# A change to a kernel

A Trainium2 kernel in Tile. Each change is traced through the code before it is run; then its result is given, and at the end why.

## The inputs

From the reference program:

~~~python
kernel_name = 'mk_flamingo_gated_d1_seqx_r4_e39b7e'
~~~

The reference program's inputs, by name, type and shape:

~~~text
x: float32 [8, 512, 256]
ctx_1024: float32 [8, 1601, 256]
g_xattn: float32 [1]
g_ffn: float32 [1]
L0_xattn_Wq: float32 [256, 256]
L0_xattn_Wk: float32 [256, 256]
L0_xattn_Wv: float32 [256, 256]
L0_xattn_Wo: float32 [256, 256]
L0_ffn_router_w: float32 [8, 256]
L0_ffn_w1: float32 [8, 256, 1024]
L0_ffn_w2: float32 [8, 1024, 256]
~~~

## The kernel

This version passes the check below.

~~~python
from contextlib import ExitStack
import concourse.bass as bass
import concourse.tile as tile
from concourse import mybir
from concourse._compat import with_exitstack
F32 = mybir.dt.float32
F32R = mybir.dt.float32r
I32 = mybir.dt.int32
U32 = mybir.dt.uint32
AF = mybir.ActivationFunctionType
ALU = mybir.AluOpType
AX = mybir.AxisListType
PS = bass.MemoryType.PSUM
DR = bass.MemoryType.DRAM
N, D, L, H, DH = 512, 256, 1601, 16, 16
E, HID = 8, 1024
NLT = 13
LP = 1602
CH = [(0, 384), (384, 384), (768, 384), (1152, 450)]
AHEAD = 3
BLK = 256
EPS = 1e-5
class Ordered:
    def __init__(self, tc, eng):
        self._tc, self._eng, self._last = tc, eng, None
    def pin(self):
        new, kind = [], self._eng.engine
        for i in reversed(self._tc.nc.cur_bb.bb.instructions):
            if i.engine == kind:
                if i.name == self._last:
                    break
                new.append(i)
            if len(new) > 24:
                break
        dep = mybir.DependencyInfo(mybir.DependencyClass.NoSync, mybir.DependencyReason.DATA)
        for i in reversed(new):
            if self._last is not None:
                self._tc.add_manual_dep(i, self._last, dep, reason="program order")
            self._last = i.name
    def __getattr__(self, name):
        f = getattr(self._eng, name)
        def g(*a, **k):
            r = f(*a, **k)
            self.pin()
            return r
        return g
@with_exitstack
def gated_xattn_moe(ctx: ExitStack, tc, x, ctxT, g1, g2, wqT, wkT, wvT, woT, rwT, w1, w2, cmat, crow, out):
    nc = tc.nc
    pe, ve, ac, po, sp = (Ordered(tc, e) for e in (nc.tensor, nc.vector, nc.scalar, nc.gpsimd, nc.sync))
    B = x.shape[0]
    T = B * N
    CAP = T
    NROW = E * CAP + BLK
    NBLK = (2 * T + E * (BLK - 1)) // BLK
    xnt = nc.dram_tensor("xn_table", (T + 128, D), F32).ap()
    lst = nc.dram_tensor("slot_list", (NROW, 2), I32).ap()
    const = ctx.enter_context(tc.tile_pool(name="const", bufs=1))
    actx = ExitStack()
    w = actx.enter_context(tc.tile_pool(name="w", bufs=1))
    dpool = actx.enter_context(tc.tile_pool(name="dscr", bufs=2, space=DR))
    cpool = actx.enter_context(tc.tile_pool(name="ctx", bufs=2))
    kstp = actx.enter_context(tc.tile_pool(name="kst", bufs=2))
    ktp = actx.enter_context(tc.tile_pool(name="kt", bufs=4))
    xp = actx.enter_context(tc.tile_pool(name="xp", bufs=1))
    sm = actx.enter_context(tc.tile_pool(name="sm", bufs=4))
    ep = actx.enter_context(tc.tile_pool(name="ep", bufs=3))
    sps = actx.enter_context(tc.tile_pool(name="sps", bufs=3, space=PS))
    avp = actx.enter_context(tc.tile_pool(name="avp", bufs=1, space=PS))
    mps = actx.enter_context(tc.tile_pool(name="mps", bufs=1, space=PS))
    XT, CT = {}, {}
    def load_x(b):
        xt = xp.tile([128, 4, D], F32, name=f"x{b}", tag="x")
        sp.dma_start(out=xt, in_=x[b].rearrange("(t p) d -> p t d", p=128))
        XT[b] = xt
    def load_ct(b, c):
        o, n = CH[c]
        ct = cpool.tile([128, 2, 450], F32, name=f"ct{b}_{c}", tag="ct")
        sp.dma_start(out=ct[:, :, 0:n], in_=ctxT[b].rearrange("(k p) l -> p k l", p=128)[:, :, o:o + n])
        CT[b, c] = ct
    ws = {}
    def load_w(nm, src, tmp=None):
        t = xp.tile([128, 2, D], F32, name="w" + nm, tag=tmp) if tmp else w.tile([128, 2, D], F32, name="w" + nm)
        sp.dma_start(out=t, in_=src.rearrange("(k p) f -> p k f", p=128))
        ws[nm] = t
    load_ct(0, 0)
    load_w("k", wkT, "an")
    load_w("v", wvT, "xnT2")
    load_ct(0, 1)
    load_x(0)
    ident = const.tile([128, 128], F32, name="ident")
    sp.dma_start(out=ident, in_=cmat[0])
    load_w("q", wqT)
    upper = const.tile([128, 128], F32, name="upper")
    sp.dma_start(out=upper, in_=cmat[1])
    rows = const.tile([128, 3, 64], F32, name="rows")
    sp.dma_start(out=rows, in_=crow)
    tg = const.tile([128, 2], F32, name="tg")
    sp.dma_start(out=tg[:, 0:1], in_=g1.rearrange("(a b) -> a b", a=1).to_broadcast([128, 1]))
    sp.dma_start(out=tg[:, 1:2], in_=g2.rearrange("(a b) -> a b", a=1).to_broadcast([128, 1]))
    load_w("o", woT)
    rw = w.tile([128, 2, E], F32, name="rw")
    sp.dma_start(out=rw, in_=rwT.rearrange("(k p) e -> p k e", p=128))
    iota8 = rows[:, 0, 0:E]
    ebase = rows[:, 1, 0:E]
    iotab = rows[:, 2, 0:NBLK]
    pidf = rows[:, 0, 63:64]
    mhalf = const.tile([128, 4], F32, name="mhalf")
    po.memset(mhalf, -0.5)
    ones = const.tile([128, 128], F32, name="ones")
    cum = const.tile([128, E], F32, name="cum")
    NV = 3
    qzs, vxs, vps = [], [], []
    for i in range(4):
        t = w.tile([128, 4, N], F32R, name=f"qz{i}")
        qzs.append(t)
    for i in range(2):
        t = w.tile([128, NLT, H, DH + 1], F32, name=f"vx{i}")
        vxs.append(t)
    for i in range(NV):
        t = w.tile([128, 4, 32], F32, name=f"vp{i}")
        vps.append(t)
    def zero_q(i):
        ve.memset(qzs[i].rearrange("p a n -> p (a n)").bitcast(F32), 0.0)
    def setup_rest():
        blank = xp.tile([128, 4, D], F32, name="blank", tag="an")
        z = blank[:, 3, :]
        po.memset(z, 0.0)
        li = blank.rearrange("p a d -> p (a d)")[:, 0:NROW // 64].bitcast(I32).rearrange("p (a c) -> p a c", c=2)
        ve.memset(li.rearrange("p a c -> p (a c)"), 0)
        ve.tensor_scalar(li[:, :, 0], li[:, :, 0], pidf, float(T), ALU.add, ALU.add)
        sp.dma_start(out=lst.rearrange("(a p) c -> p a c", p=128), in_=li)
        sp.dma_start(out=xnt[T:T + 128, :], in_=z)
        sp.dma_start(out=out[T:T + 128, :], in_=z)
    def misc(name):
        t = mps.tile([128, 512], F32, name=name, tag="misc")
        return t
    def ln_stats(src, nm):
        st = sm.tile([128, 4, 6], F32, name="st" + nm, tag="st", bufs=2)
        mv = sm.tile([128, 4, 2], F32, name="mv" + nm, tag="mv", bufs=2)
        for t in range(4):
            ve.bn_stats(st[:, t, :], src[:, t, :])
            ve.bn_aggr(mv[:, t, :], st[:, t, :])
            if t < 3:
                yield "ev", 0.4
        return mv
    def ln_apply(mv, src, dst, nm, gap=1):
        rs = sm.tile([128, 4], F32, name="rs" + nm, tag="rs", bufs=2)
        ng = sm.tile([128, 4], F32, name="nm" + nm, tag="nmn", bufs=2)
        po.tensor_scalar(rs, mv[:, :, 1], EPS, None, ALU.add)
        po.tensor_scalar(ng, mv[:, :, 0], -1.0, None, ALU.mult)
        yield "wait", gap
        po.tensor_tensor(rs, rs, mhalf, ALU.pow)
        for t in range(4):
            yield "wait", gap
            po.tensor_scalar(dst[:, t, :], src[:, t, :], ng[:, t:t + 1], rs[:, t:t + 1], ALU.add, ALU.mult)
        yield "wait", gap
    def transposed(src, dst, nm):
        for k in range(2):
            yield "pe", 0.5
            ps = misc(f"{nm}_{k}")
            for t in range(4):
                pe.transpose(ps[:, 128 * t:128 * t + 128], src[:, t, 128 * k:128 * k + 128], ident)
            yield "ev", 0.6
            ve.tensor_copy(dst[:, k, :], ps)
    class Lane:
        def __init__(self):
            self.q, self.req, self.ready, self.at = [], None, 0, -1
    posts, preps, back = Lane(), Lane(), Lane()
    lock = [None]
    def advance(lane):
        while lane.q:
            try:
                lane.req = next(lane.q[0])
                return
            except StopIteration:
                lane.q.pop(0)
                lane.req = None
    def add(lane, g):
        lane.q.append(g)
        if lane.req is None:
            advance(lane)
    evac_at = [-1]
    def fill(slot, pe_left, ev_left):
        moved = True
        while moved:
            moved = False
            for lane in ([lock[0], back] if lock[0] else [posts, preps, back]):
                if lane.req is None or lane.ready > slot:
                    continue
                kind, c = lane.req
                if kind == "wait":
                    lane.ready = slot + c
                    advance(lane)
                    moved = True
                    break
                if kind == "until":
                    if not c():
                        continue
                    advance(lane)
                    moved = True
                    break
                if kind == "pe" and pe_left >= c and evac_at[0] < slot:
                    pe_left -= c
                    advance(lane)
                    lane.at = slot
                    lock[0] = lane
                    moved = True
                    break
                if kind == "ev" and ev_left > 0 and lane.at < slot:
                    ev_left -= c
                    advance(lane)
                    if lock[0] is lane:
                        lock[0] = None
                        evac_at[0] = slot
                    moved = True
                    break
    open_splits = [0]
    def split_store(src, dst, n, dram):
        po.tensor_scalar(dst[:, 0, 0:n], src[:, 0:n], 1.0, 0.0, ALU.mult, ALU.add)
        yield "wait", 1
        po.tensor_tensor(dst[:, 1, 0:n], src[:, 0:n], dst[:, 0, 0:n].bitcast(F32), ALU.subtract)
        open_splits[0] -= 1
        yield "wait", 2
        sp.dma_start(out=dram, in_=dst[:, :, 0:n].bitcast(F32))
    def stage(b, nm, ps, n, scale, dram):
        if b == 0:
            qs = kstp.tile([128, 2, N], F32R, name="s" + nm, tag="kst")
            if scale == 1.0:
                ac.copy(qs[:, 0, 0:n], ps[:, 0:n])
                ve.tensor_tensor(qs[:, 1, 0:n], ps[:, 0:n], qs[:, 0, 0:n].bitcast(F32), ALU.subtract)
            else:
                ac.activation(qs[:, 0, 0:n], ps[:, 0:n], AF.Copy, scale=scale)
                ve.scalar_tensor_tensor(qs[:, 1, 0:n], ps[:, 0:n], scale, qs[:, 0, 0:n].bitcast(F32), ALU.mult, ALU.subtract)
            sp.dma_start(out=dram, in_=qs[:, :, 0:n].bitcast(F32))
        else:
            qr = kstp.tile([128, N], F32, name="r" + nm, tag="kraw")
            ac.activation(qr[:, 0:n], ps[:, 0:n], AF.Copy, scale=scale)
            qs = kstp.tile([128, 2, N], F32R, name="s" + nm, tag="kst")
            open_splits[0] += 1
            add(back, split_store(qr, qs, n, dram))
    def split_ct(b, c, gap):
        n = CH[c][1]
        ct = CT.pop((b, c))
        cs = cpool.tile([128, 2, 2, 450], F32R, name=f"cs{b}_{c}", tag="cs")
        if not gap:
            ac.copy(cs[:, 0, :, 0:n], ct[:, :, 0:n])
            ve.tensor_tensor(cs[:, 1, :, 0:n], ct[:, :, 0:n], cs[:, 0, :, 0:n].bitcast(F32), ALU.subtract)
        else:
            for k in range(2):
                yield "wait", gap
                po.tensor_scalar(cs[:, 0, k, 0:n], ct[:, k, 0:n], 1.0, 0.0, ALU.mult, ALU.add)
                yield "wait", gap
                po.tensor_tensor(cs[:, 1, k, 0:n], ct[:, k, 0:n], cs[:, 0, k, 0:n].bitcast(F32), ALU.subtract)
        yield "wait", gap
        CS[b, c] = cs
    CS = {}
    KD, QD = {}, {}
    def prep_q(b):
        xt = XT[b]
        yield "ev", 0.4
        mv = yield from ln_stats(xt, f"a{b}")
        yield from ln_apply(mv, xt, xt, f"a{b}", 1 if b else 0)
        xnT = xp.tile([128, 2, N], F32, name=f"xnT{b}", tag="xnT")
        yield from transposed(xt, xnT, f"tp{b}")
        qd = dpool.tile([2, D, N], F32, name=f"qd{b}", tag="qd")
        for m in range(2):
            yield "pe", 0.9
            ps = misc(f"qp{b}_{m}")
            for k in range(2):
                if k:
                    yield "pe", 0.9
                pe.matmul(ps, ws["q"][:, k, 128 * m:128 * m + 128], xnT[:, k, :], start=k == 0, stop=k == 1)
            yield "until", lambda: open_splits[0] < 2
            yield "ev", 0.5
            stage(b, f"q{b}_{m}", ps, N, -1.0 / 16.0, qd[:, 128 * m:128 * m + 128, :].rearrange("a p n -> p a n"))
        QD[b] = qd
    TERMS = ((0, 0), (0, 1), (1, 0))
    def prep_kv(b):
        kds = []
        for m in range(2):
            kd = dpool.tile([2, 128, L], F32, name=f"kd{b}_{m}", tag=f"kd{m}")
            kds.append(kd)
        vx = vxs[b % 2]
        for c, (o, n) in enumerate(CH):
            if b == 0:
                if c + 1 < len(CH) and (b, c + 1) not in CT:
                    load_ct(b, c + 1)
                drain(split_ct(b, c, 0))
            yield "until", lambda: (b, c) in CS
            cs = CS.pop((b, c))
            if b > 0 and c + 1 < len(CH):
                if c + 2 < len(CH):
                    load_ct(b, c + 2)
                add(back, split_ct(b, c + 1, 1))
            for m in range(2):
                yield "pe", 0.95
                ps = misc(f"kp{b}_{c}_{m}")
                i = 0
                for k in range(2):
                    for a, d in TERMS:
                        pe.matmul(ps[:, 0:n], ws["ks"][:, a, k, 128 * m:128 * m + 128], cs[:, d, k, 0:n], start=i == 0, stop=i == 5)
                        i += 1
                yield "until", lambda: open_splits[0] < 2
                yield "ev", 0.4
                w_ = min(n, L - o)
                stage(b, f"k{b}_{c}_{m}", ps, w_, 1.0, kds[m][:, :, o:o + w_].rearrange("a p l -> p a l"))
            lts = list(range(o // 128, (o + n - 2) // 128 + 1))
            for g in range(0, len(lts), 2):
                sub = lts[g:g + 2]
                ps = None
                for u, lt in enumerate(sub):
                    lo, r = 128 * lt - o, min(128, L - 128 * lt)
                    yield "pe", 0.7
                    if ps is None:
                        ps = misc(f"vq{b}_{lt}")
                    i = 0
                    for k in range(2):
                        for a, d in TERMS:
                            pe.matmul(ps[0:r, 256 * u:256 * u + 256], cs[:, d, k, lo:lo + r], ws["vs"][:, a, k, :], start=i == 0, stop=i == 5)
                            i += 1
                rs = [min(128, L - 128 * lt) for lt in sub]
                if len(set(rs)) == 1:
                    groups = [(0, sub[0], len(sub), rs[0])]
                else:
                    groups = [(u, lt, 1, rs[u]) for u, lt in enumerate(sub)]
                for u, lt, q, r in groups:
                    yield "ev", 0.6
                    ve.tensor_copy(vx[0:r, lt:lt + q, :, 0:DH], ps[0:r, 256 * u:256 * (u + q)].rearrange("p (s h d) -> p s h d", s=q, d=DH))
        KD[b, 0], KD[b, 1] = kds
    def prep(b):
        load_x(b)
        load_ct(b, 0)
        load_ct(b, 1)
        yield "wait", 6
        add(back, split_ct(b, 0, 1))
        yield from prep_q(b)
        yield from prep_kv(b)
    KT = {}
    def load_heads(b, hg):
        kt = ktp.tile([128, 2, L], F32R, name=f"kt{b}_{hg}", tag="kt")
        qz = qzs[hg]
        kd, qd = KD[b, hg // 2], QD[b]
        f0 = 64 * (hg % 2)
        for par in range(2):
            for r in range(4):
                p0 = 64 * par + 16 * r
                s = kd[r // 2, f0:f0 + 64, :].rearrange("(p a d) l -> a d p l", p=2, a=2)[par]
                sp.dma_start(out=kt[p0:p0 + 16, :, :].bitcast(F32), in_=s)
                s = qd[r % 2, 64 * hg:64 * hg + 64, :].rearrange("(p a d) n -> a d p n", p=2, a=2)[par]
                sp.dma_start(out=qz[p0:p0 + 16].rearrange("q (p a) n -> q a p n", a=2)[:, par].bitcast(F32), in_=s)
        KT[b, hg] = kt
    AN = {}
    open_av = [0]
    scattered = [False]
    def save_av(b, hg, a):
        avs = sm.tile([128, N], F32, name=f"avs{b}_{hg}", tag="avs", bufs=1)
        ac.copy(avs, a)
        open_av[0] += 1
        return post_hg(b, hg, avs)
    def post_hg(b, hg, avs):
        yield "wait", 1
        if hg == 0:
            an = xp.tile([128, 4, D], F32, name=f"an{b}", tag="an")
            AN[b] = an
        yield "pe", 0.5
        ps = misc(f"avt{b}_{hg}")
        for t in range(4):
            pe.transpose(ps[:, 128 * t:128 * t + 128], avs[:, 128 * t:128 * t + 128], ident)
        open_av[0] -= 1
        v = ps.rearrange("p (t j c) -> p t j c", t=4, j=4)
        yield "ev", 0.6
        rd = sm.tile([128, 4, 4], F32, name=f"rd{b}_{hg}", tag="rd", bufs=2)
        ve.reciprocal(rd, v[:, :, :, DH])
        ve.tensor_tensor(AN[b][:, :, 64 * hg:64 * hg + 64].rearrange("p t (j d) -> p t j d", d=DH), v[:, :, :, 0:DH],
                         rd.unsqueeze(3).to_broadcast([128, 4, 4, DH]), ALU.mult)
        if hg == 3:
            yield "wait", 1
            yield from post(b)
    def post(b):
        an = AN[b]
        x1 = xp.tile([128, 4, D], F32, name=f"x1{b}", tag="x1")
        sp.dma_start(out=x1, in_=x[b].rearrange("(t p) d -> p t d", p=128))
        anT = xp.tile([128, 2, N], F32, name=f"anT{b}", tag="xnT2")
        yield from transposed(an, anT, f"at{b}")
        yield "wait", 1
        for g in range(2):
            ps = None
            for i in range(2):
                t = 2 * g + i
                yield "pe", 0.9
                if ps is None:
                    ps = misc(f"op{b}_{g}")
                for k in range(2):
                    pe.matmul(ps[:, 256 * i:256 * i + 256], anT[:, k, 128 * t:128 * t + 128], ws["o"][:, k, :], start=k == 0, stop=k == 1)
            yield "ev", 0.6
            ve.scalar_tensor_tensor(x1[:, 2 * g:2 * g + 2, :].rearrange("p a d -> p (a d)"), ps, tg[:, 0:1],
                                    x1[:, 2 * g:2 * g + 2, :].rearrange("p a d -> p (a d)"), ALU.mult, ALU.add)
        yield "ev", 0.4
        mv = yield from ln_stats(x1, f"f{b}")
        sp.dma_start(out=out[N * b:N * b + N, :].rearrange("(t p) d -> p t d", p=128), in_=x1)
        xn = xp.tile([128, 4, D], F32, name=f"xm{b}", tag="an")
        yield from ln_apply(mv, x1, xn, f"f{b}")
        sp.dma_start(out=xnt[N * b:N * b + N, :].rearrange("(t p) d -> p t d", p=128), in_=xn)
        xnT = xp.tile([128, 2, N], F32, name=f"xmT{b}", tag="xnT2")
        yield from transposed(xn, xnT, f"xt{b}")
        yield "wait", 1
        yield "pe", 0.9
        ps = misc(f"lg{b}")
        for t in range(4):
            for k in range(2):
                pe.matmul(ps[:, E * t:E * t + E], xnT[:, k, 128 * t:128 * t + 128], rw[:, k, :], start=k == 0, stop=k == 1)
        yield "ev", 0.1
        lg = sm.tile([128, 4, E], F32, name=f"lgs{b}", tag="lg", bufs=1)
        ve.tensor_copy(lg.rearrange("p t e -> p (t e)"), ps[:, 0:4 * E])
        yield "ev", 0.6
        mx = sm.tile([128, 4, 8], F32, name=f"mx{b}", tag="mx", bufs=1)
        ix = sm.tile([128, 4, 8], U32, name=f"ix{b}", tag="ix", bufs=1)
        for t in range(4):
            ve.max(mx[:, t, :], lg[:, t, :])
            ve.max_index(ix[:, t, :], mx[:, t, :], lg[:, t, :])
        ee = sm.tile([128, 4], F32, name=f"ee{b}", tag="ee", bufs=2)
        po.tensor_tensor(ee, mx[:, :, 1], mx[:, :, 0], ALU.subtract)
        yield "ev", 0.4
        ixf = sm.tile([128, 2, 4], F32, name=f"ixf{b}", tag="ixf", bufs=2)
        ve.tensor_copy(ixf, ix[:, :, 0:2].rearrange("p t k -> p k t"))
        oh = sm.tile([128, 2, 4, E], F32, name=f"oh{b}", tag="oh", bufs=1)
        for k in range(2):
            ve.tensor_tensor(oh[:, k], iota8.unsqueeze(1).to_broadcast([128, 4, E]),
                             ixf[:, k, :].unsqueeze(2).to_broadcast([128, 4, E]), ALU.is_equal)
        ac.activation(ee, ee, AF.Exp)
        wt = sm.tile([128, 2, 4], F32, name=f"wt{b}", tag="wt", bufs=2)
        po.tensor_scalar(wt[:, 0, :], ee, 1.0, None, ALU.add)
        ms = sm.tile([128, 4, E], F32, name=f"ms{b}", tag="ms", bufs=1)
        po.tensor_tensor(ms, oh[:, 0], oh[:, 1], ALU.add)
        cs = sm.tile([128, 4, E], F32, name=f"cs{b}", tag="cs", bufs=1)
        for t in range(4):
            po.tensor_copy(cs[:, t, :], cum)
            po.tensor_tensor(cum, cum, ms[:, t, :], ALU.add)
        yield "wait", 2
        yield "pe", 0.9
        ps = misc(f"rk{b}")
        for t in range(4):
            pe.matmul(ps[:, E * t:E * t + E], upper, ms[:, t, :], start=True, stop=False)
            pe.matmul(ps[:, E * t:E * t + E], ones, cs[:, t, :], start=False, stop=True)
        yield "ev", 0.3
        rk = sm.tile([128, 4, E], F32, name=f"rks{b}", tag="rk", bufs=1)
        ve.tensor_tensor(rk, ps[:, 0:4 * E].rearrange("p (t e) -> p t e", e=E), ebase.unsqueeze(1).to_broadcast([128, 4, E]), ALU.add)
        ve.reciprocal(wt[:, 0, :], wt[:, 0, :])
        for k in range(2):
            po.tensor_tensor(oh[:, k], oh[:, k], rk, ALU.mult)
        yield "wait", 1
        yield "ev", 0.3
        df = sm.tile([128, 2, 4], F32, name=f"df{b}", tag="df", bufs=2)
        ve.tensor_reduce(df, oh, AX.X, ALU.add)
        di = sm.tile([128, 8], I32, name=f"di{b}", tag="di", bufs=2)
        ve.tensor_copy(di, df.rearrange("p k t -> p (k t)"))
        po.tensor_tensor(wt[:, 1, :], ee, wt[:, 0, :], ALU.mult)
        en = sm.tile([128, 8, 2], I32, name=f"en{b}", tag="en", bufs=2)
        po.tensor_scalar(en[:, :, 1].bitcast(F32), wt.rearrange("p k t -> p (k t)"), tg[:, 1:2], None, ALU.mult)
        for t in range(4):
            po.tensor_scalar(en[:, t::4, 0], pidf.to_broadcast([128, 2]), float(N * b + 128 * t), None, ALU.add)
        for i in range(8):
            yield "wait", 2
            sc = po.indirect_dma_start(out=lst, out_offset=bass.IndirectOffsetOnAxis(di[:, i:i + 1], 0),
                                       in_=en[:, i, :], in_offset=None, bounds_check=NROW - 1, oob_is_err=False)
            if scattered[0]:
                tc.declare_no_dep(sc.ins, group="slots", reason="every row of the list is written by one scatter")
            tc.add_to_no_dep_group("slots", sc.ins)
            scattered[0] = True
    def drain(g):
        for _ in g:
            pass
    for nm in ("k", "v"):
        t = w.tile([128, 2, 2, D], F32R, name=f"w{nm}s")
        ac.copy(t[:, 0], ws[nm])
        ve.tensor_tensor(t[:, 1], ws[nm], t[:, 0].bitcast(F32), ALU.subtract)
        ws[nm + "s"] = t
    for t in vps:
        po.memset(t.rearrange("p a n -> p (a n)"), 0.0)
    for t in vxs:
        po.memset(t[:, :, :, DH], 1.0)
    po.memset(cum, 0.0)
    po.memset(ones, 1.0)
    ac.activation(tg, tg, AF.Tanh)
    zero_q(0)
    drain(prep_q(0))
    zero_q(1)
    drain(prep_kv(0))
    load_heads(0, 0)
    load_heads(0, 1)
    zero_q(2)
    zero_q(3)
    load_heads(0, 2)
    load_heads(0, 3)
    setup_rest()
    its = [(b, hg, lt) for b in range(B) for hg in range(4) for lt in range(NLT)]
    NP = 2 * len(its)
    S, ET, RC, NM = {}, {}, {}, {}
    av = [None]
    todo = [(b, hg) for b in range(1, B) for hg in range(4)]
    s_done = set()
    def rows_of(lt):
        return min(128, L - 128 * lt)
    def emit_s(p):
        if p >= NP:
            return
        b, hg, lt = its[p // 2]
        pr = p % 2
        r = rows_of(lt)
        s = sps.tile([128, 2, N], F32, name=f"s{p}", tag="s")
        S[p] = s
        for h in range(2):
            pe.matmul(s[0:r, h, :], KT[b, hg][:, pr, 128 * lt:128 * lt + r], qzs[hg][:, 2 * pr + h, :], start=True, stop=True)
        if lt == NLT - 1 and pr == 1:
            s_done.add((b, hg))
    def emit_max(p):
        if p >= NP:
            return
        r = rows_of(its[p // 2][2])
        nm = sm.tile([128, 2], F32, name=f"nm{p}", tag="nm")
        ve.tensor_reduce(nm[0:r], S[p][0:r], AX.X, ALU.min)
        NM[p] = nm
    def emit_av(it):
        b, hg, lt = its[it]
        r = rows_of(lt)
        if lt == 0:
            a = avp.tile([128, N], F32, name=f"av{it}", tag="av")
            av[0] = a
        e = ET.pop(it)
        for j in range(4):
            pe.matmul(av[0][32 * j:32 * j + 32, :], vps[it % NV][0:r, j, :], e[0:r, j, :], start=lt == 0, stop=lt == NLT - 1)
    for p in range(AHEAD):
        emit_s(p)
    emit_max(0)
    emit_max(1)
    ended = None
    for p in range(NP):
        if p % 104 == 104 - AHEAD - 8 and p + 104 < NP:
            q = p
            if preps.req: print("FORCE", p, posts.req, preps.req, len(preps.q))
            while preps.req or back.req:
                fill(q, 9.0, 9.0)
                q += 1
        it, pr = p // 2, p % 2
        b, hg, lt = its[it]
        r = rows_of(lt)
        emit_max(p + 2)
        if pr == 0:
            e = ep.tile([128, 4, N], F32, name=f"e{it}", tag="e")
            ET[it] = e
            rc = sm.tile([128, 4], F32, name=f"rc{it}", tag="rc")
            RC[it] = rc
        s, nm = S.pop(p), NM.pop(p)
        rc = RC[it]
        for h in range(2):
            j = 2 * pr + h
            ac.activation(ET[it][0:r, j, :], s[0:r, h, :], AF.Exp, bias=nm[0:r, h:h + 1], scale=-1.0, accum_out=rc[0:r, j:j + 1])
        if pr == 1:
            ve.reciprocal(rc[0:r], rc[0:r])
            po.tensor_tensor(vps[it % NV][0:r, :, 0:DH + 1], vxs[b % 2][0:r, lt, 4 * hg:4 * hg + 4, :],
                             rc[0:r].unsqueeze(2).to_broadcast([r, 4, DH + 1]), ALU.mult)
        if ended is not None:
            q = p
            while open_av[0]:
                fill(q, 9.0, 9.0)
                q += 1
            add(posts, save_av(*ended))
            ended = None
        emit_s(p + AHEAD)
        if pr == 0 and it > 0:
            emit_av(it - 1)
            if lt == 0:
                ended = (*its[it - 1][:2], av[0])
        if hg == 0 and lt == 1 and pr == 0 and b + 1 < B:
            add(preps, prep(b + 1))
        fill(p, 0.95 if pr == 1 else 0.0, 0.6)
        while todo:
            b2, h2 = todo[0]
            if (b2 > 0 and (b2 - 1, h2) not in s_done) or (b2, h2 // 2) not in KD or b2 not in QD:
                break
            todo.pop(0)
            print("load", p, b2, h2)
            load_heads(b2, h2)
    emit_av(len(its) - 1)
    add(posts, save_av(*its[-1][:2], av[0]))
    p = NP
    while posts.req or preps.req or back.req:
        fill(p, 9.0, 9.0)
        p += 1
    actx.close()
    fctx = ExitStack()
    fc = fctx.enter_context(tc.tile_pool(name="fc", bufs=1))
    wp = fctx.enter_context(tc.tile_pool(name="fw", bufs=2))
    fp = fctx.enter_context(tc.tile_pool(name="fp", bufs=2))
    tps = fctx.enter_context(tc.tile_pool(name="tps", bufs=2, space=PS))
    hps = fctx.enter_context(tc.tile_pool(name="hps", bufs=3, space=PS))
    yps = fctx.enter_context(tc.tile_pool(name="yps", bufs=2, space=PS))
    ps = tps.tile([128, 512], F32, name="cnt", tag="t")
    pe.matmul(ps[:, 0:E], ones, cum, start=True, stop=True)
    ci = fc.tile([128, E], I32, name="ci")
    ve.tensor_scalar(ci, ps[:, 0:E], float(BLK - 1), None, ALU.add)
    ve.tensor_scalar(ci, ci, 8, None, ALU.arith_shift_right)
    nb = fc.tile([128, E], F32, name="nb")
    ve.tensor_copy(nb, ci)
    cb = fc.tile([128, E], F32, name="cb")
    ve.tensor_copy(cb[:, 0:1], nb[:, 0:1])
    for e in range(1, E):
        ve.tensor_tensor(cb[:, e:e + 1], cb[:, e - 1:e], nb[:, e:e + 1], ALU.add)
    be = fc.tile([128, NBLK], F32, name="be")
    bs = fc.tile([128, NBLK], F32, name="bs")
    tmp = fc.tile([128, NBLK], F32, name="tmp")
    ve.memset(be, 0.0)
    ve.memset(bs, 0.0)
    for e in range(E):
        ve.tensor_scalar(tmp, iotab, cb[:, e:e + 1], None, ALU.is_ge)
        ve.tensor_tensor(be, be, tmp, ALU.add)
        ve.scalar_tensor_tensor(bs, tmp, nb[:, e:e + 1], bs, ALU.mult, ALU.add)
    ve.tensor_tensor(bs, iotab, bs, ALU.subtract)
    ve.tensor_scalar(bs, bs, float(BLK), None, ALU.mult)
    ve.scalar_tensor_tensor(bs, be, float(CAP), bs, ALU.mult, ALU.add)
    bi = fc.tile([128, 2, NBLK], I32, name="bi")
    ve.tensor_scalar(bi[:, 0, :], bs, float(E * CAP), None, ALU.min)
    ve.tensor_scalar(bi[:, 1, :], be, float(E - 1), None, ALU.min)
    IDS, XR, XS, WA, WB, WAS, WBS, HS = {}, {}, {}, {}, {}, {}, {}, {}
    def reg(j, i, top):
        v = nc.sync.value_load(bi[0:1, j, i:i + 1], min_val=0, max_val=top)
        sp.pin()
        return v
    def load_ids(i):
        if i < NBLK:
            t = fp.tile([128, 2, 2], I32, name=f"ids{i}", tag="ids", bufs=6)
            sp.dma_start(out=t, in_=lst[bass.DynSlice(reg(0, i, E * CAP), BLK), :].rearrange("(s p) c -> p s c", p=128))
            IDS[i] = t
    def load_wa(i):
        if i < NBLK:
            t = wp.tile([128, 2, HID], F32, name=f"wa{i}", tag="wa")
            sp.dma_start(out=t, in_=w1[bass.DynSlice(reg(1, i, E - 1), 1), :, :].rearrange("o (k p) h -> p (o k) h", p=128))
            WA[i] = t
    def load_wb(i):
        if i < NBLK:
            t = wp.tile([128, 8, D], F32, name=f"wb{i}", tag="wb")
            sp.dma_start(out=t, in_=w2[bass.DynSlice(reg(1, i, E - 1), 1), :, :].rearrange("o (k p) h -> p (o k) h", p=128))
            WB[i] = t
    def gather(i):
        if i < NBLK:
            t = fp.tile([128, 2, D], F32, name=f"xr{i}", tag="xr", bufs=3)
            for s in range(2):
                po.indirect_dma_start(out=t[:, s, :], out_offset=None, in_=xnt, in_offset=bass.IndirectOffsetOnAxis(IDS[i][:, s, 0:1], 0),
                                      bounds_check=T + 127, oob_is_err=False)
            XR[i] = t
    def split_w(raw, out_, i, j, nm):
        if i >= NBLK:
            return
        if j == 0:
            t = wp.tile([128, 2, 2048], F32R, name=f"{nm}{i}", tag=nm)
            out_[i] = t
        src = raw[i].rearrange("p a b -> p (a b)")[:, 512 * j:512 * j + 512]
        dst = out_[i][:, :, 512 * j:512 * j + 512]
        ac.copy(dst[:, 0, :], src)
        ve.tensor_tensor(dst[:, 1, :], src, dst[:, 0, :].bitcast(F32), ALU.subtract)
        if j == 3:
            del raw[i]
    def xpose(i):
        if i >= NBLK:
            return
        xr = XR.pop(i)
        ps = tps.tile([128, 512], F32, name=f"xps{i}", tag="t")
        for k in range(2):
            for s in range(2):
                pe.transpose(ps[:, 256 * k + 128 * s:256 * k + 128 * s + 128], xr[:, s, 128 * k:128 * k + 128], ident)
        xs = fp.tile([128, 2, 2, BLK], F32R, name=f"xs{i}", tag="xs")
        ac.copy(xs[:, 0].rearrange("p k n -> p (k n)"), ps)
        ve.tensor_tensor(xs[:, 1].rearrange("p k n -> p (k n)"), ps, xs[:, 0].rearrange("p k n -> p (k n)").bitcast(F32), ALU.subtract)
        XS[i] = xs
    def gemm1(i, g):
        if i >= NBLK:
            return
        if g == 0:
            t = fp.tile([128, 2, 8, BLK], F32R, name=f"hs{i}", tag="hs")
            HS[i] = t
        xs, wa, hs = XS[i], WAS[i].rearrange("p a (k h) -> p a k h", k=2), HS[i]
        ps = hps.tile([128, 2, BLK], F32, name=f"hp{i}_{g}", tag="h")
        for u in range(2):
            m = 2 * g + u
            n = 0
            for k in range(2):
                for a, c in TERMS:
                    pe.matmul(ps[:, u, :], wa[:, a, k, 128 * m:128 * m + 128], xs[:, c, k, :], start=n == 0, stop=n == 5)
                    n += 1
        gl = fp.tile([128, 2, BLK], F32, name=f"gl{i}_{g}", tag="gl", bufs=3)
        ac.activation(gl, ps, AF.Gelu)
        ac.copy(hs[:, 0, 2 * g:2 * g + 2, :], gl)
        ve.tensor_tensor(hs[:, 1, 2 * g:2 * g + 2, :], gl, hs[:, 0, 2 * g:2 * g + 2, :].bitcast(F32), ALU.subtract)
        if g == 3:
            del XS[i], WAS[i]
    def gemm2(i, s):
        hs, wb = HS[i], WBS[i].rearrange("p a (k c) -> p a k c", k=8)
        ps = yps.tile([128, D], F32, name=f"yp{i}_{s}", tag="y")
        n = 0
        for k in range(8):
            for a, c in TERMS:
                pe.matmul(ps, hs[:, a, k, 128 * s:128 * s + 128], wb[:, c, k, :], start=n == 0, stop=n == 23)
                n += 1
        return ps
    def put(i, s, ps):
        ids = IDS[i]
        ys = fp.tile([128, D], F32, name=f"ys{i}_{s}", tag="ys", bufs=4)
        ve.tensor_scalar(ys, ps, ids[:, s, 1:2].bitcast(F32), None, ALU.mult)
        po.indirect_dma_start(out=out, out_offset=bass.IndirectOffsetOnAxis(ids[:, s, 0:1], 0), in_=ys, in_offset=None,
                              bounds_check=T + 127, oob_is_err=True, compute_op=ALU.add)
    for i in range(4):
        load_ids(i)
        if i < 3:
            load_wa(i) if i < 2 else None
        if i < 2:
            load_wb(i)
    for i in range(3):
        gather(i)
    for j in range(4):
        split_w(WA, WAS, 0, j, "was")
    load_wa(2)
    xpose(0)
    for g in range(4):
        gemm1(0, g)
        split_w(WA, WAS, 1, g, "was")
    xpose(1)
    for j in range(4):
        split_w(WB, WBS, 0, j, "wbs")
    for i in range(NBLK):
        load_ids(i + 4)
        load_wa(i + 3)
        load_wb(i + 2)
        gather(i + 3)
        for g in range(4):
            gemm1(i + 1, g)
            split_w(WA, WAS, i + 2, g, "was")
        xpose(i + 2)
        p0 = gemm2(i, 0)
        for j in range(3):
            split_w(WB, WBS, i + 1, j, "wbs")
        put(i, 0, p0)
        p1 = gemm2(i, 1)
        split_w(WB, WBS, i + 1, 3, "wbs")
        put(i, 1, p1)
        del HS[i], WBS[i]
    fctx.close()
_INS = ["x", "ctx_1024", "g_xattn", "g_ffn", "L0_xattn_Wq", "L0_xattn_Wk", "L0_xattn_Wv", "L0_xattn_Wo", "L0_ffn_router_w", "L0_ffn_w1", "L0_ffn_w2"]
def _layout(inputs):
    import numpy as np
    c = np.ascontiguousarray
    B = inputs["x"].shape[0]
    a = {
        "x": c(inputs["x"]),
        "ctxT": c(np.pad(np.transpose(inputs["ctx_1024"], (0, 2, 1)), ((0, 0), (0, 0), (0, LP - L)))),
        "g1": c(inputs["g_xattn"]),
        "g2": c(inputs["g_ffn"]),
        "wqT": c(np.transpose(inputs["L0_xattn_Wq"])),
        "wkT": c(np.transpose(inputs["L0_xattn_Wk"])),
        "wvT": c(np.transpose(inputs["L0_xattn_Wv"])),
        "woT": c(np.transpose(inputs["L0_xattn_Wo"])),
        "rwT": c(np.transpose(inputs["L0_ffn_router_w"])),
        "w1": c(inputs["L0_ffn_w1"]),
        "w2": c(inputs["L0_ffn_w2"]),
    }
    cm = np.zeros((2, 128, 128), np.float32)
    cm[0] = np.eye(128)
    cm[1] = np.triu(np.ones((128, 128)), 1)
    cr = np.zeros((128, 3, 64), np.float32)
    cr[:, 0, 0:E] = np.arange(E)
    cr[:, 0, 63] = np.arange(128)
    cr[:, 1, 0:E] = np.arange(E) * (B * N)
    cr[:, 2, :] = np.arange(64)
    a["cmat"], a["crow"] = cm, cr
    return a
def kernel(**inputs):
    import numpy as np
    import concourse.bacc as bacc
    from concourse.bass_utils import run_bass_kernel_spmd
    arrays = _layout({k: np.asarray(inputs[k]) for k in _INS})
    B = arrays["x"].shape[0]
    nc = bacc.Bacc("TRN2", target_bir_lowering=False, num_devices=1)
    args = [nc.dram_tensor(k, a.shape, mybir.dt.from_np(a.dtype), kind="ExternalInput").ap() for k, a in arrays.items()]
    o = nc.dram_tensor("out", (B * N + 128, D), F32, kind="ExternalOutput").ap()
    with tile.TileContext(nc) as tc:
        gated_xattn_moe(tc, *args, o)
    r = run_bass_kernel_spmd(nc, [arrays], core_ids=[0])
    return r.results[0]["out"][:B * N].reshape(B, N, D)
~~~

## The check

Each version is built for the chip and then run in the instruction-level simulator with its race detector on. The run must end, and the outputs must be finite and agree with the reference within bounds. A version can fail by a data race, a semaphore race, a deadlock, NaN or inf, wrong values, a read of memory that it has not written, or a refusal by the build. The simulator fills memory that was never written with NaN and refuses most reads of bytes that still belong to an earlier tile. Tile gives a tile its slot at its first write; tiles of one tag take their slots in the order in which the code first writes them, while other ready work may be reordered; a deadlock over slots is found when the kernel is built. The race detector takes semaphore waits and drains, with what follows from them, as order. Queue order serves between TensorE's matmuls and transposes, except in the row-tile case below; on another engine it does not order a compute instruction's write after an earlier compute instruction's read, whatever the distance. It also counts as data races, when nothing orders them, two engines on one PSUM bank and 32-partition quadrant, reads included; two matmuls from different row tiles of one tiling mode into one bank and quadrant; and two Pool instructions in which different Q7 cores both read or both write the same 16 partitions, the cores being counted from each operand's start partition. A wait on an engine's compute instruction covers its earlier compute instructions. Most reads of SBUF or PSUM bytes last written under another tensor's name are refused, padding included.

## Change 1, to the kernel above

~~~diff
--- before.py
+++ after.py
@@ -140,9 +140,10 @@
         mv = sm.tile([128, 4, 2], F32, name="mv" + nm, tag="mv", bufs=2)
         for t in range(4):
             ve.bn_stats(st[:, t, :], src[:, t, :])
-            ve.bn_aggr(mv[:, t, :], st[:, t, :])
-            if t < 3:
-                yield "ev", 0.4
+            if t:
+                ve.bn_aggr(mv[:, t - 1, :], st[:, t - 1, :])
+            yield "ev", 0.4
+        ve.bn_aggr(mv[:, 3, :], st[:, 3, :])
         return mv
     def ln_apply(mv, src, dst, nm, gap=1):
         rs = sm.tile([128, 4], F32, name="rs" + nm, tag="rs", bufs=2)
@@ -181,7 +182,9 @@
         if lane.req is None:
             advance(lane)
     evac_at = [-1]
-    def fill(slot, pe_left, ev_left):
+    dve = [0.0]
+    def fill(slot, pe_left, ev_rate):
+        dve[0] = min(dve[0] + ev_rate, 0.6)
         moved = True
         while moved:
             moved = False
@@ -207,8 +210,9 @@
                     lock[0] = lane
                     moved = True
                     break
-                if kind == "ev" and ev_left > 0 and lane.at < slot:
-                    ev_left -= c
+                if kind in ("ev", "ea") and (kind == "ea" or dve[0] > 0) and lane.at < slot:
+                    if kind == "ev":
+                        dve[0] -= c
                     advance(lane)
                     if lock[0] is lane:
                         lock[0] = None
@@ -272,7 +276,7 @@
                     yield "pe", 0.9
                 pe.matmul(ps, ws["q"][:, k, 128 * m:128 * m + 128], xnT[:, k, :], start=k == 0, stop=k == 1)
             yield "until", lambda: open_splits[0] < 2
-            yield "ev", 0.5
+            yield "ea", 0.5
             stage(b, f"q{b}_{m}", ps, N, -1.0 / 16.0, qd[:, 128 * m:128 * m + 128, :].rearrange("a p n -> p a n"))
         QD[b] = qd
     TERMS = ((0, 0), (0, 1), (1, 0))
@@ -302,7 +306,7 @@
                         pe.matmul(ps[:, 0:n], ws["ks"][:, a, k, 128 * m:128 * m + 128], cs[:, d, k, 0:n], start=i == 0, stop=i == 5)
                         i += 1
                 yield "until", lambda: open_splits[0] < 2
-                yield "ev", 0.4
+                yield "ea", 0.4
                 w_ = min(n, L - o)
                 stage(b, f"k{b}_{c}_{m}", ps, w_, 1.0, kds[m][:, :, o:o + w_].rearrange("a p l -> p a l"))
             lts = list(range(o // 128, (o + n - 2) // 128 + 1))
@@ -324,18 +328,24 @@
                     groups = [(0, sub[0], len(sub), rs[0])]
                 else:
                     groups = [(u, lt, 1, rs[u]) for u, lt in enumerate(sub)]
+                yield "ev", 0.6
                 for u, lt, q, r in groups:
-                    yield "ev", 0.6
                     ve.tensor_copy(vx[0:r, lt:lt + q, :, 0:DH], ps[0:r, 256 * u:256 * (u + q)].rearrange("p (s h d) -> p s h d", s=q, d=DH))
         KD[b, 0], KD[b, 1] = kds
     def prep(b):
-        load_x(b)
-        load_ct(b, 0)
-        load_ct(b, 1)
-        yield "wait", 6
+        if (b, 0) not in CT:
+            load_x(b)
+            load_ct(b, 0)
+            load_ct(b, 1)
+            yield "wait", 12
         add(back, split_ct(b, 0, 1))
         yield from prep_q(b)
+        if b + 1 < B:
+            load_x(b + 1)
         yield from prep_kv(b)
+        if b + 1 < B:
+            load_ct(b + 1, 0)
+            load_ct(b + 1, 1)
     KT = {}
     def load_heads(b, hg):
         kt = ktp.tile([128, 2, L], F32R, name=f"kt{b}_{hg}", tag="kt")
@@ -574,7 +584,7 @@
                 ended = (*its[it - 1][:2], av[0])
         if hg == 0 and lt == 1 and pr == 0 and b + 1 < B:
             add(preps, prep(b + 1))
-        fill(p, 0.95 if pr == 1 else 0.0, 0.6)
+        fill(p, 0.95 if pr == 1 else 0.0, 0.22)
         while todo:
             b2, h2 = todo[0]
             if (b2 > 0 and (b2 - 1, h2) not in s_done) or (b2, h2 // 2) not in KD or b2 not in QD:
~~~

### Trace

1. The hunks, in order.
- `ln_stats`: each `bn_aggr` moves one trip behind its `bn_stats`; four yields replace three. Tiles `st`, `mv` (tags of 2 slots).
- `fill`: the local `ev_left` becomes a persistent `dve[0]`, capped at 0.6.
- `fill`: new kind `"ea"`, which spends no budget.
- `prep_q`, `prep_kv`: the yield before `stage` becomes `"ea"`; PSUM tag `misc`, SBUF tags `kst`, `kraw`.
- V part: one `"ev"` before both copies instead of one for each; `misc`, `vxs`.
- `prep`: loads of x and of ct chunks 0 and 1 are moved into the previous `prep`; tags `x` (1 slot), `ct` (2 slots).
- Main loop: rate 0.22 instead of 0.6.

2. `ln_stats` by hand. t=0: stats 0, yield. t=1: stats 1, aggr 0, yield. t=2: stats 2, aggr 1. t=3: stats 3, aggr 2, yield; then aggr 3. All four columns of `mv` are written before `return mv`, each from a column of `st` already written. Each dependency through SBUF is tracked and waited for by the framework, so the changed pairing on VectorE is no race. The Trainium skill says a VectorE read-after-write needs a semaphore; here such waits are generated. In-place shapes are unchanged.

3. Slots of `st`, `mv`, `rs`, `nmn`. Can three be live? `preps` holds at most one set (`a{b}`) and `posts` at most one (`f{b}`), each lane being sequential. A third would need two sets of one lane to be live at once. `while open_av[0]` forces post(b) through by the second head group boundary of batch b+1, since `post_hg(b+1,0)` queues behind it. Two slots serve.

4. `fill` progress. `dve[0]` may fall to about -0.55, but each call adds 0.22, or in forced loops brings it to 0.6 by `min(dve[0] + ev_rate, 0.6)`. Every later slot has a positive budget after at most three calls, so no `while` loop in Python spins for ever on budget. With `lock[0]` held by `preps` at `"until"`, the list `[lock[0], back]` still moves `back`, whose requests are only `"wait"`; `open_splits` falls. Closed.

5. `"ea"`. It keeps `lane.at < slot` and reaches the same `lock[0] = None` and `evac_at[0] = slot`. After it `stage` runs at once and reads `ps` by `ac.activation`, so the single `misc` slot has its reader emitted before any other lane writes a new one. `kraw`: `open_splits[0] < 2` holds before each stage, and only `preps` calls `stage`, so at most two raw tiles await reads. `kst` first writes come inside `split_store`, sequential in `back`, so the DMA of one is emitted before the next store's first write. Closed.

6. V copies. For chunk 3, `lts` is 9..12; the pair 11, 12 has r = 128 and 65, hence two groups. Before, the lock fell at the first `"ev"` and the second copy could come later; now both are emitted together before the lock lets another `misc` in. Operands are the same ones. This narrows a slot hazard.

7. `prep` and the tags. prep(1): (1,0) is not in CT, because prep 0 was drained directly and popped its own chunks; it loads x1, ct(1,0), ct(1,1). After `prep_q(1)`, `load_x(2)` takes the sole `x` slot: the last readers of x1 are the transposes in `transposed(xt, ...)`, already emitted, and `post` uses tag `x1` from a fresh load. So the SP queue waits only on earlier PE work.
At the end of `prep_kv(1)`, ct(2,0) and ct(2,1) replace ct(1,2) and ct(1,3). Trip c=3 passed `(b, c) in CS`, set after `split_ct(1,3)` emitted its last read. Both slots are releasable.
prep(2): (2,0) is in CT if prep(1) has ended. It is added at p=106; the forced loop at p=93 runs until `preps.req` is empty. So the skip is taken correctly, `split_ct(2,0)` pops a present entry, and trip c=0 loads chunk 2 after CS(2,0) exists. The last prep has `b + 1 < B` false and loads nothing ahead. Does XT[b] exist? `load_x(b+1)` sets it a batch ahead. Closed.

8. The slower rate and Python lookups. `emit_s` needs KT of the next batch from p=101. FORCE at 93 finishes prep, and at the end of that trip (b+1,0), (b+1,1) and (b+1,2) load; the last head group loads as `s_done` fills, at p=100. No KeyError, and `kt` with 4 slots is replaced only after the old reads are emitted.

9. Is KD published before the last K store is emitted? `"wait"` advances the generator at once and delays what follows. Let k_3_1 be staged at s, with the previous subtraction just done at u=s. Back: u+1 DMA of k_2_1 and k_3_0's first op; u+3 subtraction; u+4 its DMA and k_3_1's first op; u+6; DMA of k_3_1 at u+7. The V part at normal rate needs four odd slots at 0.7 each: with s even the PE steps are s+1, s+3, s+5, s+7, and the last copy is at s+8; s odd gives s+9. KD comes after s+7. A smaller DVE rate can only delay it.
In FORCE the V part takes about four slots, but that loop also waits for `back.req`, and `load_heads` runs afterwards. The remaining window is the `while open_av[0]` loop ending exactly as KD is set and before the store; it would need prep to reach its last chunk at a head-group boundary with `posts` a whole group behind. Boundary saves are near offsets 27, 53 and 79; posts have priority, and prep's roughly 27 PE slots shared with about 14 of posts put its end near or after offset 79, mostly in FORCE. A coincidence of three slots is unlikely, though not excluded by the lines.

10. Late posts. After FORCE, `lane.at`, `lane.ready` and `evac_at` may exceed p, so posts start later; the `open_av` loop counts q upward and gets past them. `avs` (1 slot) is rewritten only after the transpose is emitted. `an` and `xnT2` are used only in `posts` after setup, in sequence. `vxs[b % 2]` is rewritten in batch b-1, after all of batch b-2's Pool reads are emitted.

11. DRAM tags `qd`, `kd0`, `kd1`: batch b-1's `load_heads` reads were emitted by p=100 of batch b-2. Nothing moved there. No added tile or larger shape exists, so space is unchanged.

12. Weighing. No certain fault was found. The riskiest new access is the early `load_x(b + 1)` into the one-slot tag `x`, closed by its place after `yield from prep_q(b)`; next is the early ct load, closed by `yield "until", lambda: (b, c) in CS`. The small residue is the timing window of step 9. The forecast is a pass.

Verdict before the run: it passes the check (chance of passing: 86 in 100).

### Result

The version passed the check.

## Why change 1 passed

A near version deadlocked:

~~~text
DeadlockException: Deadlock detected!
Tile avt0_2_1712 (needed by I-1713, InstMatmult from kernel.py::43) is waiting for a slot of tag 'misc' of pool 'mps' (bufs=1); all of that tag's slots are held by vq1_11_1653.
Tile kt1_3_1965 (needed by I-1966, InstDMACopy from kernel.py::43) is waiting for a slot of tag 'kt' of pool 'kt' (bufs=4); all of that tag's slots are held by kt0_3_445, kt1_0_1747, kt1_1_1764, kt1_2_1781.
If the tiles on a line above must be live at the same time, raise bufs= for their tag or give some of them another tag.
  line 795, in kernel: with tile.TileContext(nc) as tc:
~~~

From that version to this one:

~~~diff
--- before.py
+++ after.py
@@ -329,6 +329,6 @@
                 else:
                     groups = [(u, lt, 1, rs[u]) for u, lt in enumerate(sub)]
+                yield "ev", 0.6
                 for u, lt, q, r in groups:
-                    yield "ev", 0.6
                     ve.tensor_copy(vx[0:r, lt:lt + q, :, 0:DH], ps[0:r, 256 * u:256 * (u + q)].rearrange("p (s h d) -> p s h d", s=q, d=DH))
         KD[b, 0], KD[b, 1] = kds
~~~

The weak place is the single `misc` slot, at the V pair of chunk 3. `lts` is 9 to 12, so the last pair holds 128 and 65 rows and `groups` has two entries: two copies read one PSUM tile. An `"ev"` grant clears `lock[0]`. With the yield inside the loop, the lock falls before the second copy is written, and `posts`, first in the lane list, may write its transposes into the next `misc` tile.

The near run met this: avt0_2_1712 waits for `misc`, held by vq1_11_1653. `Ordered.pin` keeps TensorE and VectorE in code order. Likely the missing copy stood behind a VectorE reduction that needed scores queued behind those transposes. kt1_3_1965, waiting on slots that include kt0_3_445, is likely a consequence, since those score matmuls stall too.

Here one `yield "ev", 0.6` precedes the loop, so both copies are emitted before any lane resumes. The rule comes from the code and the message: a slot's last reader must precede, in code order, the next tile's first write if, with that order pinned, work ahead of the reader waits for that write or for work behind it.

The original kernel also yields inside the loop. No line there forbids the overlap; its fresh 0.6 per slot let the second copy be granted in the next slot if `posts`, which is tried first there, had no `"pe"` or `"ev"` request waiting, so timing likely protected it. At 0.22 a debt can hold that copy up to three slots.

On a chip. No chip run of this version is shown, and a pass in the simulator leaves that open.

The trace in hindsight. The forecast was right. Step 6 decided it: it found the two groups, the lock that "fell at the first" `"ev"`, and both copies now emitted together. It undervalued this, saying only that the change "narrows a slot hazard", and step 12 ranked the early `load_x(b + 1)` as riskiest, while the near run broke at the V copies. The counts hold on recount: 27 PE requests in a prep (2 + 4 + 8 + 13), 14 in a post sequence (4 + 2 + 4 + 2 + 1 + 1), 65 rows in the last V tile.

Step 9 rested on an estimate of timing for the last K store; the pass settles that doubt for the order in which this kernel emits its code.

To carry over. When the budget of an emission scheduler that pins code order is cut, check each point where a lane gives up its lock: every read of a one-slot PSUM tile must already be emitted there, because another lane may then write the next tile of that tag.
